# A change to a kernel

A Trainium2 kernel in raw Bass for eight cores. Each change is traced through the code before it is run; then its result is given, and at the end why.

## The inputs

From the reference program:

~~~python
kernel_name = 'mk_xattn_ffn_d2_seqx_r4_0f377d'
~~~

The reference program's inputs, by name, type and shape, before any split over the cores:

~~~text
x: float32 [2, 512, 1024]
ctx_4096: float32 [2, 1024, 1024]
mask_1x1xSxS2_ff0: float32 [1, 1, 512, 1024]
L0_xattn_x1_scale: float32 [1]
L0_xattn_x1_zp: float32 [1]
L0_xattn_x2_scale: float32 [1]
L0_xattn_x2_zp: float32 [1]
L0_ffn_W_base: float32 [1024, 1024]
L0_ffn_b_base: float32 [1024]
L0_ffn_W_router: float32 [8, 1024]
L0_ffn_lora_A: float32 [8, 16, 1024]
L0_ffn_lora_B: float32 [8, 1024, 16]
L1_xattn_q_proj_w: float32 [4096, 1024]
L1_xattn_k_proj_w: float32 [1024, 1024]
L1_xattn_v_proj_w: float32 [1024, 1024]
L1_xattn_o_proj_w: float32 [1024, 4096]
L1_xattn_q_norm_w: float32 [128]
L1_xattn_k_norm_w: float32 [128]
L1_ffn_A_w: float32 [512, 1024]
L1_ffn_B_w: float32 [1024, 512]
L1_ffn_Wq_w: float32 [16, 1024]
L1_ffn_keys: float32 [64, 16]
~~~

## The kernel

This version passes the check below. Parts that the changes do not touch are left out, as marked.

~~~python
from contextlib import ExitStack
import concourse.bass as bass
from concourse import mybir
F32 = mybir.dt.float32
F16 = mybir.dt.float16
I32 = mybir.dt.int32
BF16 = mybir.dt.bfloat16
ALU = mybir.AluOpType
ACT = mybir.ActivationFunctionType
NCORES = 8
P = 128
B = 2
S = 512
D = 1024
KV = 1024
KC = D // P
# ... lines 17 to 19 left out
HG = NH // NG
W512 = 512
NE, RANK = 8, 16
ER = NE * RANK
RA = NE + ER
NX, XR, RD = 64, 8, 16
BOT = NX * XR
BC = BOT // P
BLK = KC * W512
PIECES = 4
PIECE = BLK // PIECES
# ... lines 31 to 33 left out
WSC = 64.0
IWSC = 1.0 / WSC
# ... lines 36 to 39 left out
BIG = 3.0e38
SCALING_ONE = 2.0
SCALING_TWO = 2.0
PASSES = ((0, 0), (0, 1), (1, 0))
# ... lines 44 to 50 left out
UNIT_BANKS = 3
# ... lines 52 to 63 left out
FIRST, SPLITS = {}, []
for n, (name, _, _) in enumerate(ITEMS[:A_ITEM]):
    FIRST[name] = len(SPLITS)
# ... lines 67 to 80 left out
O_WITH = (2, 3, 5, 5, 6, 7, 8, 9, 10, 11, 11, 12, 13, 14, 15, 15)
FIRST_O = [name for name, _, _ in ITEMS].index("O0")
for g in range(NG):
    for c in range(PIECES):
        t = O_WITH[HG * g + c] if g < 4 else HG * g + c
# ... lines 86 to 91 stand in the diff
SPLIT_WITH[NH - 1] = (len(SPLITS) - 1,)
TILES = NH
AHEAD = 3
RING_E = 4
DIVIDED_BY_DVE = [t % HG == HG - 1 and t != 2 * HG - 1 for t in range(NH)]
# ... lines 97 to 105 left out
class Links:
    def __init__(self, eng, sem):
        self.eng, self.sem, self.n = eng, sem, 0
    def mark(self, ins):
        self.n += 1
        ins.then_inc(self.sem, 1)
    def wait(self):
        self.eng.wait_ge(self.sem, self.n)
    def __call__(self, ins):
        self.mark(ins)
        self.wait()
# ... lines 117 to 124 left out
def build(nc, x, ctx_kn, ctx_t, mask, quant, wblk, wra, lora_b, bias, normw, wqr, keys_t, out):
    with ExitStack() as mem:
        def sem(name):
            return mem.enter_context(nc.semaphore(name))
        def sb(name, shape, dt):
            return mem.enter_context(nc.sbuf_tensor(name, shape, dt))
# ... lines 131 to 154 left out
        wa_s = [k_mem[:, 2 * l * BLK:2 * l * BLK + KC * WIDE].rearrange("p (k n) -> p k n", k=KC) for l in range(2)]
# ... lines 156 to 163 left out
        maskt = sb("maskt", [P, KV], F32)
        ident = sb("ident", [P, P], F32)
        ident_b = sb("ident_b", [P, P], BF16)
        ones = sb("ones", [P, P], F16)
# ... lines 168 to 173 left out
        rs = sb("rs", [P, 2], F32)
        ss = sb("ss", [P, 2, 4, HG], F32)
        junk = sb("junk", [P, W512], BF16)
# ... lines 177 to 179 left out
        pick = sb("pick", [P, 8], F32)
        ex = sb("ex", [P, NE], F32)
        wts = sb("wts", [P, NE], F32)
        sc = sb("sc", [P, 4], F32)
        hg = sb("hg", [P, ER], F32)
# ... lines 185 to 191 stand in the diff
        w_mean = [sb(f"w_mean{l}", [P, HG], F16) for l in range(2)]
        sq_sum = sb("sq_sum", [P, 3], F32)
        rep2a, rep2b, ex2, gt = (c_mem[:, 4 * BOT + 2 * NX * i:4 * BOT + 2 * NX * (i + 1)].bitcast(F32)
                                      for i in range(4))
        zg = c_mem[:, 0:2 * BOT].bitcast(F32)
        zt = [c_mem[:, (2 + l) * BOT:(3 + l) * BOT].rearrange("p (k n) -> p k n", k=BC) for l in range(2)]
        psum = mem.enter_context(nc.psum_tensor("psum", [P, 8, W512], F32))
        bank = [psum[:, i, :] for i in range(8)]
        col_bank, prod_bank, low_bank = [bank[3], bank[4]], [bank[5], bank[6]], bank[7]
        c1_turned_bank = bank[5].bitcast(BF16).rearrange("p (k n) -> p k n", k=KT)
        turn_bank, share_bank = [bank[3], bank[4]], [bank[7], bank[2]]
        def value_bank(g, half=0):
            return bank[5 + half] if g == NG - 1 else bank[2]
        def score_bank(t):
            return 5 if t <= SINGLE or t % 2 == 0 else 0
        def normed_bank(m):
# ... lines 208 to 221 stand in the diff
        w_in = [sem(f"w_in{r}") for r in range(RING_W)]
        w_hi, w_lo = sem("w_hi"), sem("w_lo")
        half_in = {(kind, n, half): sem(f"{kind}_start{n}_{half}") for kind, n, half in FIRST_HALVES}
        start_hi, start_lo = sem("start_hi"), sem("start_lo")
        ct_in = [sem(f"ct_in{r}") for r in range(RING_T)]
        ct_hi, ct_lo = sem("ct_hi"), sem("ct_lo")
        cn_in = [sem(f"cn_in{r}") for r in range(RING_N)]
        c_lin, c_round, c2_done, c2_summed = sem("c_lin"), sem("c_round"), sem("c2_done"), sem("c2_summed")
        qc_done, v_links, gate = sem("qc_done"), sem("v_links"), sem("gate")
        unit_done, unit_used = sem("unit_done"), sem("unit_used")
        v_hi, sq_done = sem("v_hi"), sem("sq_done")
        turned, t_hi, t_lo = sem("turned"), sem("t_hi"), sem("t_lo")
        h_done = sem("h_done")
        x_lin, x_round, c1_done, c1_turned, c1_copied = (
            sem(n) for n in ("x_lin", "x_round", "c1_done", "c1_turned", "c1_copied"))
        prod_done = sem("prod_done")
        h_turned, h_hi, h_lo = sem("h_turned"), sem("h_hi"), sem("h_lo")
        low_done, exp_ask, exp_done = sem("low_done"), sem("exp_ask"), sem("exp_done")
        hg_done, hg_turned, hg_hi, hg_lo = sem("hg_done"), sem("hg_turned"), sem("hg_hi"), sem("hg_lo")
        half_done, base_done = sem("half_done"), sem("base_done")
        scored, masked, exped, recip = (sem(n) for n in ("scored", "masked", "exped", "recip"))
        normed = [sem("normed_act"), sem("normed_dve")]
# ... lines 244 to 252 stand in the diff
        def columns(q):
            return SMALL if q == FIRST["S"] else PIECE
        def staged(q):
            flat = stage[:, q % RING_W, 0:columns(q)]
            return flat.rearrange("p (k n) -> p k n", k=KC // PIECES) if SPLITS[q][0] == A_ITEM else flat
        def parts(q, l):
# ... lines 259 to 261 left out
            if item == A_ITEM:
                rows = KC // PIECES
                return wa_s[l][:, c * rows:(c + 1) * rows, NX:WIDE]
# ... lines 265 to 303 left out
        ADDED = [(g, 1) for g in range(NG - 2)] + [(NG - 2, 0), (NG - 2, 1)]
        def added(g, n):
            return ADDED.index((g, n)) + 1
        LAST_PIECES = ((0, slice(0, W512)), (1, slice(0, W512 // 2)), (1, slice(W512 // 2, W512)))
# ... lines 308 to 313 left out
        def y_piece(n, cols):
            return (bank[3] if cols.start else y_bank[n])[:, cols]
        with nc.Block() as block:
            @block.sync
            def _(sp):
                def load_w(q):
                    item, c = SPLITS[q]
                    name, blk, _ = ITEMS[item]
                    if q >= RING_W:
                        lo_wait(sp, q - RING_W)
# ... lines 324 to 327 left out
                    sp.dma_start(stage[:, q % RING_W, 0:columns(q)], src).then_inc(w_in[q % RING_W], 16)
                def load_ctx_t(t):
                    if t >= RING_T:
                        sp.wait_ge(ct_lo, t - RING_T + 1)
                    sp.dma_start(ct_f[t % RING_T], ctx_t[t, :, :]).then_inc(ct_in[t % RING_T], 16)
                def load_ctx(j):
                    if j >= RING_N:
                        sp.wait_ge(c2_done, j - RING_N + 1)
                    sp.dma_start(ctx_f[j % RING_N], ctx_kn[j, :, :]).then_inc(cn_in[j % RING_N], 16)
                for kind, n, half in FIRST_HALVES:
                    cols = start_columns(half)
                    if kind == "ct":
                        sp.dma_start(ct_f[n][:, cols], ctx_t[n, :, cols]).then_inc(half_in[kind, n, half], 16)
                    else:
                        first = n * PIECE + half * PIECE // 2
                        sp.dma_start(staged(n)[:, cols], wblk[ITEMS[0][1], :, first:first + PIECE // 2])\
                            .then_inc(half_in[kind, n, half], 16)
                load_ctx_t(RING_T)
                sp.dma_start(qp[:, :], quant).then_inc(const_in, 16)
                load_ctx_t(RING_T + 1)
                sp.dma_start(xa[:, :], x).then_inc(x_in, 16)
# ... lines 349 to 355 left out
                load_w(8)
                sp.dma_start(nw[:, :], normw).then_inc(norm_in, 16)
                load_ctx(6)
                load_w(9)
                load_ctx(7)
# ... lines 361 to 374 stand in the diff
                sp.wait_ge(out_sent, 16 * len(LAST_PIECES))
            @block.gpsimd
            def _(pool):
                nc.gpsimd.memset(ident[:, :], 0.0).then_inc(const_set, 1)
                nc.gpsimd.memset(ident_b[:, :], 0.0).then_inc(const_set, 1)
                nc.gpsimd.memset(ones[:, :], 1.0).then_inc(const_set, 1)
                nc.gpsimd.memset(off[:, :], -(RND + QMID)).then_inc(const_set, 1)
                pool.wait_ge(const_set, 4)
# ... lines 383 to 408 stand in the diff
                    item, c = SPLITS[q]
                    if c == 0:
                        slot_free(act, ITEMS[item][0])
                    if (item, c) == (A_ITEM, PIECES - 1):
                        act.wait_ge(scored, 5 * HG)
                    act.wait_ge(w_in[q % RING_W], 16 * loads_before(q, RING_W, STARTS))
                    if ITEMS[item][0] == "O7":
                        nc.scalar.activation(parts(q, 0), staged(q), ACT.Copy, scale=WSC,
                                             accum_out=w_sum[:, c:c + 1]).then_inc(w_hi, 1)
                    else:
                        nc.scalar.activation(parts(q, 0), staged(q), ACT.Copy, scale=WSC).then_inc(w_hi, 1)
                def ctx_high(t):
                    act.wait_ge(ct_in[t % RING_T], 16 * loads_before(t, RING_T, RING_T))
                    nc.scalar.activation(ctx_tile(0, t), ct_f[t % RING_T], ACT.Copy)\
# ... lines 423 to 429 left out
                def split_turned(n, banks):
                    for c in range(2):
                        act.wait_ge(h_turned, 2 * n + c + 1)
                        nc.scalar.activation(ht[0][:, 4 * c:4 * c + 4, :], banks[c].rearrange("p (k n) -> p k n", k=4),
                                             ACT.Copy).then_inc(h_hi, 1)
# ... lines 435 to 444 left out
                def unit(u):
# ... lines 446 to 456 left out
                    for j in range(HG):
                        ins = nc.scalar.activation(junk[:, j * P:(j + 1) * P], bank[u % UNIT_BANKS][:, j * P:(j + 1) * P],
                                                   ACT.Square, accum_out=ss[:, m % 2, 0, j:j + 1])
                    ins.then_inc(sq_done, 1)
                    if m and u < NU - LATE:
                        turned_high(m - 1)
                def between(u):
# ... lines 464 to 467 left out
                    if u == 2:
                        act.wait_ge(h_done, 1)
                        nc.scalar.activation(h[:, :], h[:, :], ACT.Relu, scale=qc[:, 0:1], bias=qp[:, 1:2])\
                            .then_inc(x_lin, 1)
                    if u == 3:
                        act.wait_ge(const_set, 6)
                        act.wait_ge(x_round, 1)
                        nc.scalar.activation(c1, h[:, :], ACT.Identity, bias=off[:, 0:1], accum_out=rs[:, 0:1])\
                            .then_inc(c1_done, 1)
                    if u == C1_TURN:
                        act.wait_ge(c1_turned, 1)
                        nc.scalar.activation(c1t, c1_turned_bank, ACT.Copy).then_inc(c1_copied, 1)
# ... lines 480 to 482 left out
                        act.wait_ge(exp_ask, 1)
                        nc.scalar.activation(ex[:, :], lg[:, 0:NE], ACT.Exp, bias=sc[:, 0:1]).then_inc(exp_done, 1)
                    if u == BASE1:
                        act.wait_ge(hg_turned, 1)
# ... lines 487 to 492 stand in the diff
                    nc.scalar.activation(prob[r], prob[r], ACT.Exp, bias=stat[:, 0, r:r + 1], scale=-1.0,
                                         accum_out=stat[:, 1, r:r + 1]).then_inc(exped, 1)
                def value_high(g, half=0):
                    act.wait_ge(o_done, g + half + 1)
# ... lines 497 to 499 left out
                    nc.scalar.activation(ot[g % 2][0][:, cols], value_bank(g, half)[:, cols], ACT.Copy).then_inc(o_hi, 1)
                def divide(t):
                    r = t % RING_E
                    act.wait_ge(recip, t + 1)
                    nc.scalar.activation(prob[r], prob[r], ACT.Copy, scale=stat[:, 2, r:r + 1]).then_inc(normed[0], 1)
                for kind, n, half in FIRST_HALVES:
                    cols = start_columns(half)
                    act.wait_ge(half_in[kind, n, half], 16)
                    if kind == "ct":
                        nc.scalar.activation(ctx_tile(0, n)[:, cols], ct_f[n][:, cols], ACT.Copy)\
# ... lines 510 to 524 left out
                for t in range(TILES):
# ... lines 526 to 534 left out
                    for c in range(2):
                        act.wait_ge(p_turned, 2 * t + c + 1)
                        nc.scalar.activation(pt[g % 2][0][:, 4 * c:4 * c + 4, i * P:(i + 1) * P],
                                             turn_bank[c].rearrange("p (k n) -> p k n", k=4), ACT.Copy).then_inc(p_hi, 1)
# ... lines 539 to 547 left out
                def square_sum(i):
# ... lines 549 to 552 left out
                    nc.scalar.activation(junk[:, cols], h_piece(i), ACT.Square, accum_out=sq_sum[:, i:i + 1])\
                        .then_inc(sq_summed, 1)
                def last_high(c):
                    act.wait_ge(h_turned, 5 + c)
                    nc.scalar.activation(ht[0][:, 4 * c:4 * c + 4, :], h4_bank[c].rearrange("p (k n) -> p k n", k=4),
                                         ACT.Copy).then_inc(h_hi, 1)
                square_sum(0)
                last_high(0)
                square_sum(1)
# ... lines 562 to 571 stand in the diff
                def low(q):
                    dve.wait_ge(w_hi, q + 1)
                    nc.vector.scalar_tensor_tensor(parts(q, 1), staged(q), WSC, parts(q, 0), ALU.mult, ALU.subtract)\
                        .then_inc(w_lo, 1)
                def ctx_low(t):
                    dve.wait_ge(ct_hi, t + 1)
                    nc.vector.tensor_tensor(ctx_tile(1, t), ct_f[t % RING_T],
                                            ctx_tile(0, t), ALU.subtract)\
                        .then_inc(ct_lo, 1)
                def ctx_round(j):
                    dve.wait_ge(c_lin, j + 1)
                    nc.vector.tensor_scalar(ctx_f[j % RING_N], ctx_f[j % RING_N], QMAX, RND, ALU.min, ALU.add)\
                        .then_inc(c_round, 1)
                def ctx_shift(j):
                    dve.wait_ge(c_round, j + 1)
                    nc.vector.tensor_scalar(c2[:, j, :], ctx_f[j % RING_N], RND + QMID, None, ALU.subtract)\
# ... lines 588 to 596 left out
                def whole_stats():
                    link.wait()
                    dve.sem_inc(gate, 1)
# ... lines 600 to 609 left out
                def split_turned(n, banks):
                    for c in range(2):
                        dve.wait_ge(h_hi, 2 * n + c + 1)
                        nc.vector.tensor_tensor(ht[1][:, 4 * c:4 * c + 4, :], banks[c].rearrange("p (k n) -> p k n", k=4),
                                                ht[0][:, 4 * c:4 * c + 4, :], ALU.subtract).then_inc(h_lo, 1)
                def turned_low(m):
# ... lines 616 to 618 left out
                    if kind == "K":
                        dst = [k[:, HG * b:HG * (b + 1), t * P:(t + 1) * P] for k in kt]
                        nc.vector.tensor_tensor(dst[1], src, dst[0], ALU.subtract).then_inc(t_lo, 1)
# ... lines 622 to 625 left out
                def unit(u):
                    kind, b, t = UNITS[u]
                    src = bank[u % UNIT_BANKS]
                    if kind == "V":
                        dve.wait_ge(v_hi, u + 1)
                        nc.vector.scalar_tensor_tensor(v[1][:, b, t, :], src, IWSC, v[0][:, b, t, :],
                                                       ALU.mult, ALU.subtract).then_inc(unit_used, 1)
# ... lines 633 to 646 left out
                def route():
                    dve.wait_ge(low_done, 1)
                    link(nc.vector.tensor_scalar(lg[:, 0:NE], low_bank[:, 0:NE], IWSC, None, ALU.mult))
                    dve.sem_inc(gate, 1)
# ... lines 651 to 653 left out
                    dve.sem_inc(gate, 1)
                    link(nc.vector.match_replace(rep[:, :], pick[:, :], lg[:, :], BIG))
                    dve.wait_ge(exp_done, 1)
                    link(nc.vector.scalar_tensor_tensor(wts[:, :], rep[:, 0:NE], BIG, ex[:, :], ALU.is_equal, ALU.mult,
                                                        accum_out=sc[:, 1:2]))
# ... lines 659 to 665 left out
                def between(u):
# ... lines 667 to 675 left out
                    if u == 2:
                        dve.wait_ge(x_lin, 1)
                        nc.vector.tensor_scalar(h[:, :], h[:, :], QMAX, RND, ALU.min, ALU.add).then_inc(x_round, 1)
# ... lines 679 to 687 left out
                    if u == PRODUCT:
# ... lines 689 to 697 left out
                        link.wait()
                        stats()
                    if u == PRODUCT + 1:
# ... lines 701 to 703 left out
                        link(nc.vector.tensor_tensor(xa[:, :], xa[:, :], biast, ALU.add))
# ... lines 705 to 708 left out
                    if u == BASE1:
                        dve.wait_ge(hg_hi, 1)
                        nc.vector.tensor_tensor(hgt[1][:, :], low_bank[:, 256:256 + ER], hgt[0][:, :], ALU.subtract)\
                            .then_inc(hg_lo, 1)
                    if u == LORA:
                        dve.wait_ge(base_done, 1)
                        for n in range(2):
                            link.mark(nc.vector.scalar_tensor_tensor(x_half(n), prod_bank[n], IWSC, x_half(n),
                                                                     ALU.mult, ALU.add))
                        link.wait()
                        stats()
# ... lines 720 to 725 stand in the diff
                for kind, n, half in FIRST_HALVES:
                    cols = start_columns(half)
                    firsts += not half
                    if not half:
                        dve.wait_ge(start_hi, firsts)
                    if kind == "ct":
                        if half:
                            dve.wait_ge(ct_hi, n + 1)
                        nc.vector.tensor_tensor(ctx_tile(1, n)[:, cols], ct_f[n][:, cols], ctx_tile(0, n)[:, cols],
                                                ALU.subtract).then_inc(ct_lo if half else start_lo, 1)
                    else:
                        if half:
                            dve.wait_ge(w_hi, n + 1)
                        nc.vector.scalar_tensor_tensor(parts(n, 1)[:, cols], staged(n)[:, cols], WSC, parts(n, 0)[:, cols],
                                                       ALU.mult, ALU.subtract).then_inc(w_lo if half else start_lo, 1)
# ... lines 741 to 743 left out
                link(nc.vector.tensor_scalar(qc[:, 2:3], qp[:, 1:2], -1.0, QMID, ALU.mult, ALU.add))
# ... lines 745 to 749 left out
                def add_mask(t):
# ... lines 751 to 754 left out
                    dve.sem_inc(gate, 1)
                    nc.vector.tensor_tensor_reduce(
                        out=prob[r].rearrange("p (n w) -> p n w", n=2), in0=psum[:, score_bank(t):score_bank(t) + 2, :],
                        in1=maskt[:, :].rearrange("p (n w) -> p n w", n=2), scale=-1.0, scalar=BIG,
                        op0=ALU.add, op1=ALU.min, accum_out=stat[:, 0, r:r + 1]).then_inc(masked, 1)
# ... lines 760 to 767 left out
                def value_low(g, half=0):
                    dve.wait_ge(o_hi, g + half + 1)
                    cols = value_columns(g, half)
                    nc.vector.tensor_tensor(ot[g % 2][1][:, cols], value_bank(g, half)[:, cols], ot[g % 2][0][:, cols],
                                            ALU.subtract).then_inc(o_lo, 1)
# ... lines 773 to 780 left out
                for u in range(NU - LATE):
                    unit(u)
                    between(u)
                    if u in SCORE_AFTER:
                        if SCORE_AFTER[u] == 0:
                            dve.wait_ge(mask_in, 16)
# ... lines 787 to 791 left out
                for t in range(TILES):
# ... lines 793 to 805 left out
                    for c in range(2):
                        part = [p[:, 4 * c:4 * c + 4, i * P:(i + 1) * P] for p in pt[g % 2]]
                        dve.wait_ge(p_hi, 2 * t + c + 1)
                        nc.vector.tensor_tensor(part[1], turn_bank[c].rearrange("p (k n) -> p k n", k=4), part[0],
                                                ALU.subtract).then_inc(p_lo, 1)
                    if t == TILES - 1:
                        value_low(NG - 1, 0)
                        dve.wait_ge(share_used, added(NG - 2, 0))
                        dve.sem_inc(gate, 1)
# ... lines 815 to 819 left out
                    for n, q in enumerate(SPLIT_WITH.get(t, ())):
# ... lines 821 to 826 left out
                nc.vector.scalar_tensor_tensor(w_mean[1][:, :], w_sum[:, :], 1.0 / D, w_mean[0][:, :],
                                               ALU.mult, ALU.subtract).then_inc(mean_lo, 1)
                share_add(NG - 2, 1)
                dve.wait_ge(share_used, added(NG - 2, 1))
                dve.sem_inc(gate, 1)
                half_stats(1)
                value_low(NG - 1, 1)
                whole_stats()
                first, first_w, first_eps, centre, gain = (st[:, i:i + 1] for i in (15, 16, 17, 18, 19))
                link(first_rsqrt(nc, st[:, 14:15], first))
# ... lines 837 to 843 stand in the diff
                    dve.wait_ge(share_done, 2 * (NG - 1) + i + 1)
                    n, cols = H_PIECES[i]
                    nc.vector.scalar_tensor_tensor(h_piece(i), last_share(n, cols), first_w, h_piece(i), ALU.mult, ALU.add)\
                        .then_inc(h_done, 1)
                def last_add(i):
                    n, cols = H_PIECES[i]
                    nc.vector.scalar_tensor_tensor(x_half(n)[:, cols], last_share(n, cols), IWSC, x_half(n)[:, cols],
                                                   ALU.mult, ALU.add).then_inc(last_used, 1)
                def last_low(c):
                    dve.wait_ge(h_hi, 5 + c)
                    nc.vector.tensor_tensor(ht[1][:, 4 * c:4 * c + 4, :], h4_bank[c].rearrange("p (k n) -> p k n", k=4),
                                            ht[0][:, 4 * c:4 * c + 4, :], ALU.subtract).then_inc(h_lo, 1)
                var, half_y, gain_w = st[:, 14:15], st[:, 13:14], st[:, 16:17]
                root = Links(dve, root_links)
# ... lines 858 to 870 left out
                def root_square():
                    root.mark(nc.vector.scalar_tensor_tensor(half_y, gain, -0.5, gain, ALU.mult, ALU.mult))
                def root_scale():
                    root.wait()
                    root.mark(nc.vector.tensor_tensor(half_y, half_y, var, ALU.mult))
                def root_step():
                    root.wait()
                    root.mark(nc.vector.scalar_tensor_tensor(gain, half_y, 1.5, gain, ALU.add, ALU.mult))
                def chain_wait():
                    link.wait()
                    dve.sem_inc(gate, 1)
# ... lines 882 to 884 left out
                root_step()
                root.wait()
                root_square()
                root_scale()
                root_step()
# ... lines 890 to 926 stand in the diff
                    dve.wait_ge(last_used, i + 1)
                    dve.wait_ge(y_done, i + 1)
                    nc.vector.scalar_tensor_tensor(x_half(n)[:, cols], y_piece(n, cols), sc2[:, 3:4], x_half(n)[:, cols],
                                                   ALU.mult, ALU.add).then_inc(y_added, 1)
            @block.tensor
            def _(pe):
                def product(dst, left, right, first=True, last=True):
                    n = len(left)
                    for k in range(n):
                        for l, r in PASSES:
                            ins = nc.tensor.matmul(dst, left[k][l], right[k][r], start=(first and k == 0 and (l, r) == PASSES[0]),
                                                   stop=(last and k == n - 1 and (l, r) == PASSES[-1]))
                    return ins
                def warm(dst, n):
                    for _ in range(n):
                        nc.tensor.matmul(dst, ones[:, :], ones[:, :].unsqueeze(1).broadcast_to([P, W512 // P, P]),
                                         start=True, stop=True)
                def turn_half(banks, c, done):
                    for j in range(4):
                        k = 4 * c + j
                        ins = nc.tensor.transpose(banks[c][:, j * P:(j + 1) * P], h[:, k * P:(k + 1) * P], ident[:, :])
                    ins.then_inc(done, 1)
# ... lines 949 to 953 left out
                def unit(u, chunks=range(KC)):
# ... lines 955 to 962 left out
                    if name == "Q0":
                        pe.wait_ge(h_lo, 4)
                    if u >= UNIT_BANKS:
                        pe.wait_ge(unit_used, u - UNIT_BANKS + 1)
                    for k in chunks:
                        if u == 0 and k < 2 * STARTS and k % 2 == 0:
                            pe.wait_ge(start_lo, first_half("w", k // 2))
                        elif (new and k % 2 == 0) or (u == 0 and k < 2 * STARTS):
                            lo_wait(pe, FIRST[name] + k // 2)
                        for l, r in PASSES:
                            left = ht[l][:, k, :] if kind == "Q" else ctx_s[l][:, t, k, :]
                            ins = nc.tensor.matmul(bank[u % UNIT_BANKS], left, w[r][:, k, :],
                                                   start=(k == 0 and (l, r) == PASSES[0]),
                                                   stop=(k == KC - 1 and (l, r) == PASSES[-1]))
                    if k == KC - 1:
                        ins.then_inc(unit_done, 1)
                def turn_unit(m):
# ... lines 980 to 982 left out
                    for j in range(HG):
                        ins = nc.tensor.transpose(normed_bank(m)[:, j * P:(j + 1) * P], kn[m % 2][:, j * P:(j + 1) * P],
                                                  ident[:, :])
                    ins.then_inc(turned, 1)
                def between(u):
                    wra_s, lb_s = small_views()
                    if u == C1_TURN:
                        pe.wait_ge(const_set, 6)
                        pe.wait_ge(c1_done, 1)
                        for k in range(KC):
                            ins = nc.tensor.transpose(c1_turned_bank[:, k, :], c1[:, k * P:(k + 1) * P], ident_b[:, :])
                        ins.then_inc(c1_turned, 1)
                    if u == PRODUCT:
# ... lines 996 to 998 left out
                        for n in range(2):
                            nc.tensor.matmul(col_bank[n], ones[:, :], c2_sum[:, n * W512:(n + 1) * W512], start=True, stop=True)
                            for k in range(KT):
                                ins = nc.tensor.matmul(prod_bank[n], c1t[:, k, :], c2[:, k, n * W512:(n + 1) * W512],
                                                       start=(k == 0), stop=(k == KT - 1))
                        ins.then_inc(prod_done, 1)
# ... lines 1005 to 1007 left out
                    if u == LOW:
                        pe.wait_ge(h_lo, 2)
                        lo_wait(pe, FIRST["S"])
                        product(low_bank[:, 0:RA], [[x[:, k, :] for x in ht] for k in range(KC)],
                                [[x[:, k, :] for x in wra_s] for k in range(KC)]).then_inc(low_done, 1)
                    for o, at in enumerate((LOW, BASE1)):
                        if u == at:
                            if o:
                                pe.wait_ge(hg_done, 1)
                                nc.tensor.transpose(low_bank[:, 256:256 + ER], hg[:, :], ident[:, :]).then_inc(hg_turned, 1)
                            w = blocks(f"B{o}", KC)
                            split_wait(pe, f"B{o}")
                            product(prod_bank[o], [[x[:, k, :] for x in ht] for k in range(KC)],
                                    [[x[:, k, :] for x in w] for k in range(KC)], last=False).then_inc(half_done, 1)
                    if u == LORA:
                        pe.wait_ge(hg_lo, 1)
                        lo_wait(pe, FIRST["S"] + 1)
                        for o in range(2):
                            ins = product(prod_bank[o], [[x[:, :] for x in hgt]],
                                          [[x[:, o * W512:(o + 1) * W512] for x in lb_s]], first=False)
                        ins.then_inc(base_done, 1)
# ... lines 1029 to 1040 stand in the diff
                        pe.wait_ge(t_lo, len(NORMED))
                    else:
                        pe.wait_ge(masked, t - 1)
                    for n in range(2):
                        for l, r in PASSES:
                            ins = nc.tensor.matmul(bank[score_bank(t) + n], qt[l][:, t, :],
                                                   kt[r][:, g, n * W512:(n + 1) * W512],
                                                   start=((l, r) == PASSES[0]), stop=((l, r) == PASSES[-1]))
                    ins.then_inc(scored, 1)
                def turn(t):
                    by_dve = DIVIDED_BY_DVE[t]
                    pe.wait_ge(normed[by_dve], DIVIDED_BY_DVE[:t + 1].count(by_dve))
                    for c in range(2):
# ... lines 1054 to 1057 left out
                        for j in range(4):
                            k = 4 * c + j
                            ins = nc.tensor.transpose(turn_bank[c][:, j * P:(j + 1) * P], prob[t % RING_E][:, k * P:(k + 1) * P],
                                                      ident[:, :])
                        ins.then_inc(p_turned, 1)
                def weigh(g, quarter):
# ... lines 1064 to 1069 left out
                    for k in (2 * quarter, 2 * quarter + 1):
                        for l, r in PASSES:
                            ins = nc.tensor.matmul(value_bank(g), v[l][:, g // HG, k, g % HG * P:(g % HG + 1) * P],
                                                   pt[g % 2][r][:, k, :], start=(k == 0 and (l, r) == PASSES[0]),
                                                   stop=(k == KT - 1 and (l, r) == PASSES[-1]))
                    if quarter == 3:
                        ins.then_inc(o_done, 1)
                def weigh_half(half):
# ... lines 1078 to 1080 left out
                    for k in range(KT):
                        for l, r in PASSES:
                            ins = nc.tensor.matmul(value_bank(g, half)[:, cols], v[l][:, g // HG, k, g % HG * P:(g % HG + 1) * P],
                                                   pt[g % 2][r][:, k, cols], start=(k == 0 and (l, r) == PASSES[0]),
                                                   stop=(k == KT - 1 and (l, r) == PASSES[-1]))
                    ins.then_inc(o_done, 1)
                def share(g, n):
# ... lines 1088 to 1092 left out
                    if g == 0 and n == 0:
                        for i in heads:
                            lo_wait(pe, SPLITS.index((FIRST_O, i)))
                            ins = product(share_bank[n], [[x[:, i * P:(i + 1) * P] for x in ot[g % 2]]],
                                          [[x[:, i, 0:W512] for x in w]], first=i == 0, last=False)
                        ins.then_inc(share_done, 1)
                        return
                    split_wait(pe, f"O{g}")
                    ins = product(share_bank[n], [[x[:, i * P:(i + 1) * P] for x in ot[g % 2]] for i in heads],
                                  [[x[:, i, n * W512:(n + 1) * W512] for x in w] for i in heads],
                                  first=g == 0 or (g - 1, n) in ADDED, last=(g, n) in ADDED)
                    ins.then_inc(share_done, 1)
# ... lines 1105 to 1141 left out
                def last_piece(i):
                    n, cols = H_PIECES[i]
                    product(last_share(n, cols), *last_parts(range(HG), n, cols)).then_inc(share_done, 1)
                def last_turn(c, chunks):
                    for k in chunks:
                        ins = nc.tensor.transpose(h4_bank[c][:, k % 4 * P:(k % 4 + 1) * P], h[:, k * P:(k + 1) * P], ident[:, :])
                    if k % 4 == 3:
                        ins.then_inc(h_turned, 1)
# ... lines 1150 to 1156 left out
                product(mean_bank, [[x[:, i * P:(i + 1) * P] for x in ot[(NG - 1) % 2]] for i in range(HG)],
                        [[x[:, i:i + 1] for x in w_mean] for i in range(HG)]).then_inc(mean_done, 1)
                product(share_bank[0], *last_parts(range(HG // 2, HG), 0, whole), first=False).then_inc(share_done, 1)
# ... lines 1160 to 1166 left out
                wb = blocks("B", BC)
                def z_pass(half, l, r, chunks=range(KC)):
                    first = half * (NX + BOT // 2)
                    dst = z_half[1] if half else z_bank[0][:, 0:NX + BOT // 2]
                    for k in chunks:
                        ins = nc.tensor.matmul(dst, ht[l][:, k, :], wa_s[r][:, k, first:(WIDE if half else NX + BOT // 2)],
# ... lines 1173 to 1179 stand in the diff
                pe.wait_ge(h_done, 6)
                last_turn(1, range(6, 8))
                z_pass(0, 0, 1, halves[0])
                pe.wait_ge(h_lo, 5)
                z_pass(0, 1, 0, halves[0])
                pe.wait_ge(h_hi, 6)
                z_pass(0, 0, 0, halves[1])
# ... lines 1187 to 1215 stand in the diff
           L1_ffn_A_w, L1_ffn_B_w, L1_ffn_Wq_w, L1_ffn_keys):
    import numpy as np
    import concourse.bacc as bacc
    from concourse.bass_utils import run_bass_kernel_spmd
    def blocks(w):
        return np.asarray(w).reshape(-1, W512, KC, P).transpose(0, 3, 2, 1).reshape(-1, P, BLK)
# ... lines 1222 to 1229 left out
    shared = {
        "quant": np.broadcast_to(np.concatenate(scalars, axis=1), (P, 4)),
        "wblk": wblk,
        "wra": ra.reshape(RA, KC, P).transpose(2, 1, 0).reshape(P, SMALL),
# ... lines 1234 to 1250 left out
    ins = [nc.dram_tensor(n, a.shape, mybir.dt.from_np(a.dtype), kind="ExternalInput").ap()
# ... lines 1252 to 1256 left out
~~~

## The check

Each version is built for the chip and then run in the instruction-level simulator with its race detector on. The run must end, and the outputs must be finite and agree with the reference within bounds. A version can fail by a data race, a semaphore race, a deadlock, NaN or inf, wrong values, a read of memory that it has not written, or a refusal by the build. The simulator fills memory that was never written with NaN and refuses most reads of bytes that still belong to an earlier tile. The race detector takes semaphore waits and drains, with what follows from them, as order. Queue order serves between TensorE's matmuls and transposes, except in the row-tile case below; on another engine it does not order a compute instruction's write after an earlier compute instruction's read, whatever the distance. It also counts as data races, when nothing orders them, two engines on one PSUM bank and 32-partition quadrant, reads included; two matmuls from different row tiles of one tiling mode into one bank and quadrant; and two Pool instructions in which different Q7 cores both read or both write the same 16 partitions, the cores being counted from each operand's start partition. A wait on an engine's compute instruction covers its earlier compute instructions. Most reads of SBUF or PSUM bytes last written under another tensor's name are refused, padding included.

## Change 1, to the kernel above

~~~diff
--- before.py
+++ after.py
@@ -86,6 +86,7 @@
         SPLIT_WITH[t] = SPLIT_WITH.get(t, ()) + (SPLITS.index((FIRST_O + g, c)),)
         if t in BESIDE_O:
             SPLIT_WITH[t] += (SPLITS.index(BESIDE_O[t]),)
+MIX_WITH = 27
 WIDE = NX + W512
 FIRST_O_END = SPLITS.index((FIRST_O, PIECES - 1))
 SPLIT_WITH[NH - 2] += SPLIT_WITH[NH - 1]
@@ -185,7 +186,7 @@
         hgt = [sb(f"hgt{l}", [P, ER], F16) for l in range(2)]
         stat = sb("stat", [P, 3, RING_E], F32)
         wq = sb("wq", [P, KC * RD], F32)
-        mix = sb("mix", [P, KC * NX], F32)
+        m_s = [sb(f"m_s{l}", [P, KC * NX], F16) for l in range(2)]
         m16 = sb("m16", [P, 2, 8], F32)
         sc2 = sb("sc2", [P, 4], F32)
         w_sum = sb("w_sum", [P, HG], F32)
@@ -208,14 +209,20 @@
             if m >= len(NORMED) - 2:
                 return bank[len(NORMED) - 1 - m]
             return bank[7] if m >= ONE_TURN else bank[3 + m % 2]
-        h4_bank, z_bank, zt_bank, y_bank = [bank[0], bank[1]], [bank[3], bank[4]], bank[5], [bank[0], bank[1]]
+        h4_bank, z_bank, y_bank = [bank[0], bank[1]], [bank[3], bank[4]], [bank[0], bank[1]]
+        GATED = (range(0, 1), range(1, 2), range(2, BC))
+        zt_bank = [bank[5], bank[6], bank[7]]
         z_half = [z_bank[0][:, NX:NX + BOT // 2], z_bank[1][:, BOT // 2:BOT]]
-        sco = z_bank[0][:, 0:NX]
+        mix_bank, sco = bank[6], z_bank[0][:, 0:NX]
         mean_bank = bank[4][:, 0:1]
-        def zt_half(l, half):
-            return zt[l][:, half * BC // 2:(half + 1) * BC // 2, :]
-        def zt_turned(half):
-            return zt_bank.rearrange("p (k n) -> p k n", k=BC)[:, half * BC // 2:(half + 1) * BC // 2, :]
+        def zt_part(l, i):
+            return zt[l][:, GATED[i].start:GATED[i].stop, :]
+        def zt_turned(i):
+            return zt_bank[i][:, 0:len(GATED[i]) * P].rearrange("p (k n) -> p k n", n=P)
+        def z_part(i):
+            first = z_half[GATED[i].start * 2 // BC]
+            start = GATED[i].start % (BC // 2) * P
+            return first[:, start:start + len(GATED[i]) * P]
         norm_in = sem("norm_in")
         const_in, const_set, x_in, bias_in, mask_in, router_in = (
             sem(n) for n in ("const_in", "const_set", "x_in", "bias_in", "mask_in", "router_in"))
@@ -244,9 +251,10 @@
         p_turned, p_hi, p_lo = sem("p_turned"), sem("p_hi"), sem("p_lo")
         o_done, o_hi, o_lo = sem("o_done"), sem("o_hi"), sem("o_lo")
         share_done, share_used, last_used = sem("share_done"), sem("share_used"), sem("last_used")
-        mix_scaled, mix_made, mix_summed, mix_split = (
-            sem(n) for n in ("mix_scaled", "mix_made", "mix_summed", "mix_split"))
-        exp2_ask, exp2_done, z_done, zg_done = sem("exp2_ask"), sem("exp2_done"), sem("z_done"), sem("zg_done")
+        wq_turned, wq_copied, mix_clear, mix_done, mix_hi, mix_lo, mix_moved = (
+            sem(n) for n in ("wq_turned", "wq_copied", "mix_clear", "mix_done", "mix_hi", "mix_lo", "mix_moved"))
+        exp2_ask, exp2_biased, exp2_done, z_done, zg_done = (
+            sem(n) for n in ("exp2_ask", "exp2_biased", "exp2_done", "z_done", "zg_done"))
         z_turned, z_hi, z_lo = sem("z_turned"), sem("z_hi"), sem("z_lo")
         y_done, y_added, out_sent = sem("y_done"), sem("y_added"), sem("out_sent")
         mean_lo, mean_done, sq_summed, root_links = sem("mean_lo"), sem("mean_done"), sem("sq_summed"), sem("root_links")
@@ -361,14 +369,12 @@
                 sp.dma_start(biast, bias).then_inc(bias_in, 16)
                 for q in range(10, len(SPLITS)):
                     load_w(q)
-                    if q == FIRST["Q2"] + 1:
+                    if q == FIRST["K1"]:
+                        sp.dma_start(maskt[:, :], mask).then_inc(mask_in, 16)
                         sp.dma_start(wq[:, :], wqr).then_inc(router_in, 16)
-                        sp.wait_ge(h_turned, 4)
-                        sp.dma_start(h[:, :], keys_t.rearrange("r e -> (r e)").unsqueeze(0).broadcast_to([P, RD * NX]))\
-                            .then_inc(router_in, 16)
-                    if q == FIRST["Q6"]:
-                        sp.wait_ge(mix_summed, RD)
-                        sp.dma_start(maskt[:, :], mask).then_inc(mask_in, 16)
+                        sp.wait_ge(mix_clear, 1)
+                        for k in range(KC):
+                            sp.dma_start(h[k * RD:(k + 1) * RD, k * NX:(k + 1) * NX], keys_t).then_inc(router_in, 16)
                 for i, (n, cols) in enumerate(LAST_PIECES):
                     sp.wait_ge(y_added, i + 1)
                     sp.dma_start(out[:, n * W512 + cols.start:n * W512 + cols.stop], x_half(n)[:, cols]).then_inc(out_sent, 16)
@@ -383,26 +389,13 @@
                 for m in (ident, ident_b):
                     nc.gpsimd.affine_select(out=m[:, :], in_=m[:, :], compare_op=ALU.not_equal, fill=1.0, base=0,
                                             pattern=[[-1, P]], channel_multiplier=1).then_inc(const_set, 1)
-                pool.wait_ge(router_in, 32)
-                nc.gpsimd.tensor_scalar(wq[:, :], wq[:, :], WSC, None, ALU.mult).then_inc(mix_scaled, 1)
-                pool.wait_ge(mix_scaled, 1)
-                mix_s, prod_s = (m[:, :].rearrange("p (k n) -> p k n", k=KC) for m in (mix, maskt[:, 0:KC * NX]))
-                for r in range(RD):
-                    row = h[:, r * NX:(r + 1) * NX].unsqueeze(1).broadcast_to([P, KC, NX])
-                    factors = wq[:, :].rearrange("p (k r) -> p k r", k=KC)[:, :, r:r + 1].broadcast_to([P, KC, NX])
-                    if r:
-                        pool.wait_ge(mix_summed, r)
-                    nc.gpsimd.tensor_tensor(prod_s if r else mix_s, row, factors, ALU.mult).then_inc(mix_made, 1)
-                    pool.wait_ge(mix_made, r + 1)
-                    if r == 0:
-                        pool.sem_inc(mix_summed, 1)
-                    else:
-                        nc.gpsimd.tensor_tensor(mix_s, mix_s, prod_s, ALU.add).then_inc(mix_summed, 1)
-                pool.wait_ge(mix_summed, RD)
+                pool.wait_ge(h_turned, 4)
+                nc.gpsimd.memset(h[:, 0:KC * NX], 0.0).then_inc(mix_clear, 1)
+                pool.wait_ge(mix_lo, 1)
                 pool.wait_ge(scored, TILES // 2)
-                nc.gpsimd.tensor_copy(wa_s[0][:, :, 0:NX], mix_s).then_inc(mix_split, 1)
-                pool.wait_ge(mix_split, 1)
-                nc.gpsimd.tensor_tensor(wa_s[1][:, :, 0:NX], mix_s, wa_s[0][:, :, 0:NX], ALU.subtract).then_inc(mix_split, 1)
+                for l in range(2):
+                    nc.gpsimd.tensor_copy(wa_s[l][:, :, 0:NX], m_s[l][:, :].rearrange("p (k n) -> p k n", k=KC))\
+                        .then_inc(mix_moved, 1)
             @block.scalar
             def _(act):
                 def high(q):
@@ -487,6 +480,12 @@
                         nc.scalar.activation(hgt[0][:, :], low_bank[:, 256:256 + ER], ACT.Copy).then_inc(hg_hi, 1)
                     if u == H3_TURN:
                         split_turned(1, prod_bank)
+                    if u == MIX_WITH - 1:
+                        act.wait_ge(wq_turned, 1)
+                        nc.scalar.activation(hg[:, :], mix_bank[:, 0:KC * RD], ACT.Copy).then_inc(wq_copied, 1)
+                    if u == MIX_WITH:
+                        act.wait_ge(mix_done, 1)
+                        nc.scalar.activation(m_s[0][:, :], mix_bank, ACT.Copy, scale=WSC).then_inc(mix_hi, 1)
                 def exp(t):
                     r = t % RING_E
                     act.wait_ge(masked, t + 1)
@@ -562,10 +561,13 @@
                 square_sum(2)
                 last_high(1)
                 act.wait_ge(exp2_ask, 1)
+                nc.scalar.activation(sc2[:, 0:1], m16[:, 0, 0:1], ACT.Copy, scale=rs[:, 0:1]).then_inc(exp2_biased, 1)
+                act.wait_ge(exp2_biased, 1)
+                act.wait_ge(exp2_ask, 2)
                 nc.scalar.activation(ex2, sco, ACT.Exp, scale=st[:, 16:17], bias=sc2[:, 0:1]).then_inc(exp2_done, 1)
-                for half in range(2):
-                    act.wait_ge(z_turned, half + 1)
-                    nc.scalar.activation(zt_half(0, half), zt_turned(half), ACT.Copy).then_inc(z_hi, 1)
+                for i in range(len(GATED)):
+                    act.wait_ge(z_turned, i + 1)
+                    nc.scalar.activation(zt_part(0, i), zt_turned(i), ACT.Copy).then_inc(z_hi, 1)
             @block.vector
             def _(dve):
                 link = Links(dve, v_links)
@@ -720,6 +722,10 @@
                         normalise()
                     if u == H3_TURN:
                         split_turned(1, prod_bank)
+                    if u == MIX_WITH:
+                        dve.wait_ge(mix_hi, 1)
+                        nc.vector.scalar_tensor_tensor(m_s[1][:, :], mix_bank, WSC, m_s[0][:, :],
+                                                       ALU.mult, ALU.subtract).then_inc(mix_lo, 1)
                 link.mark(nc.vector.memset(lg[:, :], -BIG))
                 link(nc.vector.memset(pick[:, :], -BIG))
                 firsts = 0
@@ -837,7 +843,6 @@
                 link(nc.vector.tensor_scalar(first_w, first, IWSC, None, ALU.mult))
                 link(nc.vector.tensor_scalar(first_eps, first, first, LN_EPS, ALU.mult, ALU.mult))
                 dve.wait_ge(mean_done, 1)
-                dve.wait_ge(mix_split, 2)
                 link(nc.vector.scalar_tensor_tensor(centre, mean_bank, IWSC, st[:, 12:13], ALU.mult, ALU.add))
                 link(nc.vector.tensor_scalar(h[:, :], xa[:, :], centre, first, ALU.subtract, ALU.mult))
                 def h_add(i):
@@ -890,37 +895,40 @@
                 root.wait()
                 root_square()
                 root_scale()
+                root_step()
+                root.wait()
+                root.mark(nc.vector.tensor_scalar(gain_w, gain, IWSC, None, ALU.mult))
+                root(nc.vector.tensor_scalar(rs[:, 0:1], gain, -IWSC, None, ALU.mult))
                 dve.wait_ge(z_done, 1)
                 dve.sem_inc(gate, 1)
                 link.mark(nc.vector.max(m16[:, 0, :], sco))
-                root_step()
-                chain_wait()
+                link.wait()
+                dve.sem_inc(exp2_ask, 1)
                 link.mark(nc.vector.match_replace(rep2a, m16[:, 0, :], sco, -BIG))
-                root.wait()
-                root(nc.vector.tensor_scalar(gain_w, gain, IWSC, None, ALU.mult))
-                nc.vector.tensor_scalar(sc2[:, 0:1], m16[:, 0, 0:1], -1.0, gain_w, ALU.mult, ALU.mult).then_inc(exp2_ask, 1)
-                chain_wait()
+                link.wait()
+                dve.sem_inc(exp2_ask, 1)
                 link.mark(nc.vector.max(m16[:, 1, :], rep2a))
                 chain_wait()
                 link(nc.vector.match_replace(rep2b, m16[:, 1, :], rep2a, -BIG))
                 dve.wait_ge(exp2_done, 1)
-                link(nc.vector.scalar_tensor_tensor(gt, rep2b, -BIG, ex2, ALU.is_equal, ALU.mult,
-                                                    accum_out=sc2[:, 1:2]))
-                def gate_z(half):
-                    experts, cols = slice(half * NX // 2, (half + 1) * NX // 2), slice(half * BOT // 2, (half + 1) * BOT // 2)
-                    dve.wait_ge(z_done, half + 1)
-                    nc.vector.scalar_tensor_tensor(zg[:, cols].rearrange("p (e r) -> p e r", r=XR),
-                                                   z_half[half].rearrange("p (e r) -> p e r", r=XR), IWSC,
-                                                   gt[:, experts].unsqueeze(2).broadcast_to([P, NX // 2, XR]),
+                link(nc.vector.scalar_tensor_tensor(gt, rep2b, -BIG, ex2, ALU.is_equal, ALU.mult))
+                def gate_z(i):
+                    experts = slice(GATED[i].start * P // XR, GATED[i].stop * P // XR)
+                    dve.wait_ge(z_done, 1 + (GATED[i].start >= BC // 2))
+                    nc.vector.scalar_tensor_tensor(zg[:, GATED[i].start * P:GATED[i].stop * P].rearrange("p (e r) -> p e r", r=XR),
+                                                   z_part(i).rearrange("p (e r) -> p e r", r=XR), IWSC,
+                                                   gt[:, experts].unsqueeze(2).broadcast_to([P, len(GATED[i]) * P // XR, XR]),
                                                    ALU.mult, ALU.mult).then_inc(zg_done, 1)
-                def gated_low(half):
-                    dve.wait_ge(z_hi, half + 1)
-                    nc.vector.tensor_tensor(zt_half(1, half), zt_turned(half), zt_half(0, half), ALU.subtract)\
-                        .then_inc(z_lo, 1)
+                def gated_low(i):
+                    dve.wait_ge(z_hi, i + 1)
+                    nc.vector.tensor_tensor(zt_part(1, i), zt_turned(i), zt_part(0, i), ALU.subtract).then_inc(z_lo, 1)
                 gate_z(0)
+                gate_z(1)
                 gated_low(0)
-                gate_z(1)
                 gated_low(1)
+                gate_z(2)
+                link(nc.vector.scalar_tensor_tensor(rep2a, rep2b, -BIG, ex2, ALU.is_equal, ALU.mult, accum_out=sc2[:, 1:2]))
+                gated_low(2)
                 link(nc.vector.reciprocal(sc2[:, 2:3], sc2[:, 1:2]))
                 link(nc.vector.tensor_scalar(sc2[:, 3:4], sc2[:, 2:3], gain, SCALING_TWO * IWSC, ALU.mult, ALU.mult))
                 for i, (n, cols) in enumerate(LAST_PIECES):
@@ -1029,12 +1037,20 @@
                     if u == H3_TURN:
                         pe.wait_ge(h_done, 3)
                         turn_rows(prod_bank, h_turned)
+                    if u == MIX_WITH - 1:
+                        pe.wait_ge(router_in, 16 * (KC + 1))
+                        pe.wait_ge(h_lo, 4)
+                        nc.tensor.transpose(mix_bank[:, 0:KC * RD], wq[:, :], ident[:, :]).then_inc(wq_turned, 1)
+                    if u == MIX_WITH:
+                        pe.wait_ge(wq_copied, 1)
+                        nc.tensor.matmul(mix_bank, hg[:, :], h[:, 0:KC * NX], start=True, stop=True).then_inc(mix_done, 1)
                 def score(t):
                     g = t // HG
                     if t % HG == 0:
                         pe.wait_ge(t_lo, max(NORMED.index(LAST_UNIT["K", g // HG]), NORMED.index(LAST_UNIT["Q", g])) + 1)
                     if t == 0:
                         pe.wait_ge(h_lo, 4)
+                        pe.wait_ge(mix_lo, 1)
                     elif t <= SINGLE:
                         pe.wait_ge(masked, t)
                     elif t == SINGLE + 1:
@@ -1173,7 +1189,7 @@
                                                start=(k == 0 and (l, r) == (0, 0)), stop=(k == KC - 1 and (l, r) == (1, 0)))
                     return ins
                 split_wait(pe, "A")
-                pe.wait_ge(mix_split, 2)
+                pe.wait_ge(mix_moved, 2)
                 halves = range(KC // 2), range(KC // 2, KC)
                 pe.wait_ge(h_hi, 5)
                 z_pass(0, 0, 0, halves[0])
@@ -1187,29 +1203,30 @@
                 z_pass(0, 0, 1, halves[1])
                 pe.wait_ge(h_lo, 6)
                 z_pass(0, 1, 0, halves[1]).then_inc(z_done, 1)
-                def turn_z(half):
-                    pe.wait_ge(zg_done, half + 1)
+                def turn_z(i):
+                    pe.wait_ge(zg_done, i + 1)
                     pe.wait_ge(last_used, 3)
-                    for k in range(half * BC // 2, (half + 1) * BC // 2):
-                        ins = nc.tensor.transpose(zt_bank[:, k * P:(k + 1) * P], zg[:, k * P:(k + 1) * P], ident[:, :])
+                    for j, k in enumerate(GATED[i]):
+                        ins = nc.tensor.transpose(zt_bank[i][:, j * P:(j + 1) * P], zg[:, k * P:(k + 1) * P], ident[:, :])
                     ins.then_inc(z_turned, 1)
-                def y_half(n, half, cols=slice(0, W512)):
-                    pe.wait_ge(z_lo, half + 1)
-                    ks = range(half * BC // 2, (half + 1) * BC // 2)
-                    return product(y_piece(n, cols), [[x[:, k, :] for x in zt] for k in ks],
-                                   [[x[:, k, n * W512 + cols.start:n * W512 + cols.stop] for x in wb] for k in ks],
-                                   first=half == 0, last=half == 1)
+                def y_part(n, cols, i):
+                    pe.wait_ge(z_lo, i + 1)
+                    return product(y_piece(n, cols), [[x[:, k, :] for x in zt] for k in GATED[i]],
+                                   [[x[:, k, n * W512 + cols.start:n * W512 + cols.stop] for x in wb] for k in GATED[i]],
+                                   first=i == 0, last=i == len(GATED) - 1)
                 z_pass(1, 0, 0)
                 z_pass(1, 0, 1)
+                turn_z(0)
+                turn_z(1)
                 z_pass(1, 1, 0).then_inc(z_done, 1)
-                turn_z(0)
                 split_wait(pe, "B")
-                y_half(0, 0)
-                turn_z(1)
-                for n, cols in LAST_PIECES[1:]:
-                    y_half(n, 0, cols)
                 for n, cols in LAST_PIECES:
-                    y_half(n, 1, cols).then_inc(y_done, 1)
+                    y_part(n, cols, 0)
+                    y_part(n, cols, 1)
+                    if n == 0:
+                        turn_z(2)
+                for n, cols in LAST_PIECES:
+                    y_part(n, cols, 2).then_inc(y_done, 1)
 def kernel(x, ctx_4096, mask_1x1xSxS2_ff0, L0_xattn_x1_scale, L0_xattn_x1_zp, L0_xattn_x2_scale, L0_xattn_x2_zp,
            L0_ffn_W_base, L0_ffn_b_base, L0_ffn_W_router, L0_ffn_lora_A, L0_ffn_lora_B, L1_xattn_q_proj_w,
            L1_xattn_k_proj_w, L1_xattn_v_proj_w, L1_xattn_o_proj_w, L1_xattn_q_norm_w, L1_xattn_k_norm_w,
~~~

### Trace

**Step 1. Inventory, in diff order.**
- `MIX_WITH = 27` is new.
- `mix` (F32, 512 columns) becomes two F16 `m_s` tiles.
- `GATED` = ranges (0,1), (1,2), (2,4); `zt_bank` = banks 5, 6, 7; `mix_bank` = bank 6; new helpers `zt_part`, `z_part`, and `zt_turned` rewritten.
- Semaphores: `wq_turned`, `wq_copied`, `mix_clear`, `mix_done`, `mix_hi`, `mix_lo`, `mix_moved`, `exp2_biased` replace the old mix set.
- SP: mask, `wq` and eight key-block loads are issued at `FIRST["K1"]`.
- Pool: the 16-step product loop goes; a memset of `h` and two copies to `wa_s` come.
- ACT: `hg` copy at u=26, `m_s[0]` at u=27, bias on ACT, three z parts.
- DVE: `m_s[1]` at u=27; the `mix_split` wait goes; the top-k chain is reordered; there are three gates and a second sum.
- PE: transpose at 26, matmul at 27, score(0) waits `mix_lo`, new `turn_z`/`y_part` order.

**Step 2. Mix arithmetic.** `wq` is [128, 8·16]. Its transpose has rows (k,r) and columns p. ACT copies it into `hg`, which is [P, ER] with ER = 8·16 = 128 in F32, so it fits exactly. Key blocks sit at `h[k*16:(k+1)*16, k*64:(k+1)*64]`: k=0 is rows 0–15, columns 0–63; k=3 is 48–63, 192–255; k=7 is 112–127, 448–511. The product `hg.T @ h` gives out[p, k·64+e] = Σ_r wq[p,k,r]·key[r,e], the old sum. The output is 512 fp32 columns, one bank. `scale=WSC` and the DVE `WSC` with `ALU.subtract` give the high and low halves of 64·mix, as before.

**Step 3. Is `h` free and fully written?** Pool waits `h_turned` ≥ 4, the same value the old broadcast DMA used, then clears columns 0:512. SP waits `mix_clear` 1 before the blocks. PE waits `16 * (KC + 1)` = 144 = nine DMAs of 16 (one `wq`, eight keys), a full total, so no partial count can satisfy it. The matmul reads only 0:512 on 128 rows, all cleared. No NaN can enter.

**Step 4. The removed DVE wait.** `dve.wait_ge(mix_split, 2)` guarded the later rewrite of `h`. DVE has now waited `mix_hi` 1, which follows `mix_done` (the PE read of `h`), which follows `router_in` 144 and hence the memset. The rewrite is ordered after every earlier access.

**Step 5. `hg` and bank 6.** ACT writes `hg` after `wq_turned`; the older PE read of `hg` ended in `hg_turned`, for which ACT waited at BASE1. In bank 6 the H3 turn is read by ACT and DVE; PE waits `h_lo` 4, which covers both. ACT reads the transposed `wq`; PE waits `wq_copied` before overwriting. ACT then DVE read the product, separated by `mix_hi`. score(0) writes banks 5 and 6 after `mix_lo`. Turns meanwhile use banks 3, 4, 7, 1, 0; units use 0–2. No two engines meet in bank 6.

**Step 6. Can this chain deadlock?** SP blocks at the first K1 piece until PE passes H3_TURN. PE at 26 needs SP to have reached it, and score(0) must come after u=27. `ITEMS`, H3_TURN, SCORE_AFTER and LATE are left out. The replaced mask load stood at the Q6 load, which suggests late scores, but that is not proof. PE reads `h_lo` 4 at Q0 too. The printed lines show no cycle; this remains open.

**Step 7. `wa_s` copies.** Pool waits `mix_lo` and `scored` 16. The highest router column written is 7·576+63 = 4095, below 4·1024, while A's piece 3 separately waits `scored` 20. Both copies use the same start partition, so each Q7 core keeps its own 16 partitions. They touch different tiles, and PE waits `mix_moved` 2. `m_s` is 2·512·2 = 2048 bytes, equal to `mix`.

**Step 8. Mask.** `maskt` no longer holds Pool products, so its load needs no release; DVE still waits `mask_in` 16.

**Step 9. Top-k chain.** `root_step()`, `root.wait()`, then `gain_w` and `rs` are written, and `root(...)` waits for both. Does `gain_w` (column 16) overwrite `first_w` while `h_add` reads it, now that it comes before the `z_done` wait? Each root wait covers earlier DVE instructions, the `h_add` ones included, and several root steps precede it, which closes that. `max` is completed by `link.wait()`, then `exp2_ask` 1; ACT computes m16·(−gain/64), waits `exp2_biased`, and only at `exp2_ask` 2 reads `sco`. The second increment follows the finished `match_replace`, so ACT and DVE do not meet in bank 3. The next DVE read of bank 3 follows `exp2_done`. ACT's `m16[:, 0]` and DVE's `m16[:, 1]` are different bytes.

**Step 10. Gates.** `z_part`: i=0 is half 0, columns 0:128; i=1 has 1·2//4 = 0, columns 128:256; i=2 is half 1, columns 0:256. Experts are 0:16, 16:32, 32:64. Waits on `z_done` are 1, 1, 2. PE runs `turn_z(0)` and `turn_z(1)` before the last pass of half 1; they need `zg_done` 1 and 2, which need only `z_done` 1. DVE's `gate_z(2)` needs `z_done` 2, and PE reaches it after `turn_z(1)`, which does not wait on `gated_low`. No cycle there. `turn_z` also needs `last_used` 3. The calls of `last_add` are left out, but none stands in the printed gate section, and the final loop waits for them.

**Step 11. Banks 5, 6, 7 at the tail.** The last value halves in 5 and 6 were consumed before `turn_z`, and the last shares' banks 7 and 5 are released by `last_used` 3. ACT copies part i after `z_turned` i+1; DVE subtracts after `z_hi` i+1. While they read 5, PE writes 6 or 4. Half 1's open group is in bank 4, so the transposes' clearing of written-bits in 5 and 6 leaves it alone, as the Trainium skill on PSUM confines that clearing to one bank.

**Step 12. Output.** Pieces accumulate in banks 0, 1 and 3. Each starts with i=0 and stops with i=2, with k = 0, 1, 2–3 each once. The bank 3 piece is first written after `z_lo` 2, which lies behind `gate_z(1)`, the last DVE read of bank 3, and behind ACT's exp. `turn_z(2)` occurs once, at n=0; each piece then waits `z_lo` 3. `y_done` reaches 3.

**Step 13. Second sum.** It writes `rep2a`, whose last reader was `match_replace`, already waited by `link`. `sc2[:, 1:2]` feeds the reciprocal after `link`. The same expression is summed, so the values hold.

**Step 14. Weighing.** No race, value or operand fault was found. The riskiest new access is PE's mix product in bank 6 beside the scores, closed by `pe.wait_ge(mix_lo, 1)`. The residual risk is a deadlock through the unseen item order at K1. The forecast is a pass.

Verdict before the run: it passes the check (chance of passing: 80 in 100).

### Result

The version passed the check. It also gave the right result on a Trainium2 chip.

## Why change 1 passed

A near version failed with a data race:

~~~text
PsumBankConflict: PSUM bank conflict (core 0): Activation READ(psum) and the earlier DVE READ(psum) both use PSUM bank 3, partitions 0-31, and nothing orders them: the earlier instruction is DVE instruction #767 and engine Activation is only synchronized with DVE instructions through #766.
Prior Instruction I-2720 : DVE MatchReplace out=[dt.float32@c_mem_set+1024:[[8192, 128], [1, 64]]] in=[dt.float32@m16_set:[[16, 128], [1, 8]], dt.float32@psum_set+1536:[[4096, 128], [1, 64]]] imm_value=-3e+38  update:S[v_links]++1
[cut]
~~~

From that version to this one:

~~~diff
--- before.py
+++ after.py
@@ -564,4 +564,5 @@
                 nc.scalar.activation(sc2[:, 0:1], m16[:, 0, 0:1], ACT.Copy, scale=rs[:, 0:1]).then_inc(exp2_biased, 1)
                 act.wait_ge(exp2_biased, 1)
+                act.wait_ge(exp2_ask, 2)
                 nc.scalar.activation(ex2, sco, ACT.Exp, scale=st[:, 16:17], bias=sc2[:, 0:1]).then_inc(exp2_done, 1)
                 for i in range(len(GATED)):
@@ -905,5 +906,6 @@
                 dve.sem_inc(exp2_ask, 1)
                 link.mark(nc.vector.match_replace(rep2a, m16[:, 0, :], sco, -BIG))
-                chain_wait()
+                link.wait()
+                dve.sem_inc(exp2_ask, 1)
                 link.mark(nc.vector.max(m16[:, 1, :], rep2a))
                 chain_wait()
~~~

`sco` is `z_bank[0][:, 0:NX]`, in bank 3. DVE reads it twice, in `max` and in `match_replace(rep2a, m16[:, 0, :], sco, -BIG)`, and ACT reads it in the Exp. Two engines on one bank and quadrant need an order even when both only read; the check and the Trainium skill on PSUM both say so.

The bias needs only the `max`, so `exp2_ask` 1 is raised after that. The Exp must also come after the `match_replace`. DVE runs `link.wait()` and then a second `dve.sem_inc(exp2_ask, 1)`, and ACT runs `act.wait_ge(exp2_ask, 2)` before the Exp. The increment stands behind the completion wait, so it cannot fire early. The next DVE read of bank 3, `gate_z(0)`, follows `dve.wait_ge(exp2_done, 1)`.

The near version had `chain_wait()` there, which incremented `gate`, and ACT had no second wait. Its message names exactly this: DVE MatchReplace at `psum_set+1536` (3 · 512, bank 3) is instruction #767, and Activation was synchronized only through #766. The two changed places supply the missing order.

The mix product in bank 6 is ordered by `wq_turned`, `wq_copied`, `mix_done`, `mix_hi` and `mix_lo`.

The trace in hindsight. The forecast was right. Step 9 decided it: it found that ACT reads `sco` only at `exp2_ask` 2, after the finished `match_replace`, which is the order the near version lacked. Step 14 ranked the bank 6 product as riskiest instead; that chain is also closed.

Step 6 left open a deadlock through the unseen `ITEMS` order; the run ended, which settles it. Step 10 rested on `last_add` calls that are left out, and step 7 on the unseen layout of `k_mem`; the passing run reported no fault in either. The chip's right result comes from its own run, not from the simulator's.

To carry over. When an early signal lets ScalarE start on a VectorE result, check whether a later VectorE instruction still reads the same PSUM bank that ScalarE will read. The early count does not order that read; a completion wait and a further count can, or the later read can wait for ScalarE's, as `gate_z(0)` does on `exp2_done`.
